# A change to a kernel

A Trainium2 kernel in Tile for eight cores. Each change is traced through the code before it is run; then its result is given, and at the end why.

## The inputs

From the reference program:

~~~python
kernel_name = 'mk_decoder_preln_d1_seqx_r8_ae37d6'
~~~

The reference program's inputs, by name, type and shape, before any split over the cores:

~~~text
x: bfloat16 [32, 64, 512]
ctx_4096: bfloat16 [32, 64, 512]
L0_attn_qkv_w: bfloat16 [12288, 512]
L0_attn_out_w: bfloat16 [512, 4096]
L0_attn_gate_w: bfloat16 [4096, 512]
L0_attn_norm_w: bfloat16 [4096]
L0_xattn_Wq: bfloat16 [64, 64]
L0_xattn_bq: bfloat16 [64]
L0_xattn_Wk: bfloat16 [64, 64]
L0_xattn_bk: bfloat16 [64]
L0_xattn_Wv: bfloat16 [64, 64]
L0_xattn_bv: bfloat16 [64]
L0_ffn_identity: bfloat16 [512, 512]
~~~

## The kernel

This version passes the check below.

~~~python
from contextlib import ExitStack
import ml_dtypes
import numpy as np
import concourse.bass as bass
import concourse.tile as tile
from concourse import mybir
BF = mybir.dt.bfloat16
F32 = mybir.dt.float32
ALU = mybir.AluOpType
ACT = mybir.ActivationFunctionType
AX = mybir.AxisListType
GROUPS = [list(range(8))]
ALL = ("core_a", "core_b", "hbm")
NJ = 4
NH = 4
def input_shard_spec():
    return {
        "L0_attn_qkv_w": (ALL, None),
        "L0_attn_gate_w": (ALL, None),
        "L0_attn_out_w": (None, ALL),
        "L0_attn_norm_w": (ALL,),
    }
def _constants():
    heads, layer, n_layers = 32, 1, 32
    base = 1.0 / 2.0 ** (8.0 / heads)
    factor = 1.0 - layer / (n_layers - 1 + 1e-5) + 1e-5
    slope = base ** (np.arange(heads) + 1.0) * factor
    p = np.arange(128)
    same = (p[:, None] // 64) == (p[None, :] // 64)
    diff = p[None, :] - p[:, None]
    keep = same & (diff >= 0)
    mask = np.where(keep[None], np.exp(-slope[:, None, None] * np.maximum(diff, 0)[None]), 0.0)
    mask = mask.reshape(8, NH, 128, 128).transpose(0, 2, 1, 3).reshape(8, 128, NH * 128)
    ident = np.eye(128)
    sel = np.zeros((128, 4, 64))
    for t in range(4):
        for c in range(16):
            sel[c::16, t, 4 * c + t] = 1.0
    twice = np.concatenate([np.eye(128)[:, :64], np.eye(128)[:, :64]], axis=1)
    common = np.concatenate([ident, sel.reshape(128, 256), twice], axis=1)
    return mask.astype(ml_dtypes.bfloat16), common.astype(ml_dtypes.bfloat16)
def kernel(tc, ins, outs):
    nc = tc.nc
    mask_np, common_np = _constants()
    mask_d = nc.inline_tensor(mask_np, name="decay_mask")
    common_d = nc.inline_tensor(common_np, name="ident_sel")
    x, ctx = ins["x"], ins["ctx_4096"]
    qkvw, gw, ow = ins["L0_attn_qkv_w"], ins["L0_attn_gate_w"], ins["L0_attn_out_w"]
    with ExitStack() as es:
        P = es.enter_context(tc.sbuf_pool(name="const", bufs=1))
        W = es.enter_context(tc.sbuf_pool(name="work", bufs=3))
        S = es.enter_context(tc.sbuf_pool(name="small", bufs=4))
        PS = es.enter_context(tc.psum_pool(name="psum", bufs=2))
        es.enter_context(nc.allow_non_contiguous_dma(reason="small parameter vectors"))
        ET = mybir.EngineType
        es.enter_context(tc.manual_schedule(engines={ET.PE, ET.Activation, ET.DVE, ET.SP}))
        common = P.tile([128, 512], BF, name="common")
        ident = common[:, 0:128]
        sel = common[:, 128:384].rearrange("p (t c) -> p t c", t=4)
        twice = common[0:64, 384:512]
        ctxs = P.tile([64, 4, 512], BF, name="ctxs")
        wqk = P.tile([64, 192], BF, name="wqk")
        bqk = P.tile([64, 3], BF, name="bqk")
        uf = P.tile([64, 1], F32, name="uf")
        bvf = P.tile([128, 1], F32, name="bvf")
        bvrow = P.tile([1, 64], BF, name="bvrow")
        xs = [P.tile([128, 4, 512], BF, name=f"xs{j}") for j in range(NJ)]
        xT = [P.tile([128, 4, 4, 128], BF, name=f"xT{j}") for j in range(NJ)]
        wqkT = P.tile([128, 4, 4, 256], BF, name="wqkT")
        wvT = P.tile([128, 4, 512], BF, name="wvT")
        gT = P.tile([128, 4, 512], BF, name="gT")
        oT = P.tile([128, 4, 512], BF, name="oT")
        iT = P.tile([128, 4, 512], BF, name="iT")
        nw = P.tile([128, 4], BF, name="nw")
        nwf = P.tile([128, 4], F32, name="nwf")
        mask = P.tile([128, 4, 128], BF, name="mask")
        xres = P.tile([128, 3, 512], BF, name="xres")
        ones = P.tile([128, 128], BF, name="ones")
        avg = P.tile([128, 128], BF, name="avg")
        mhalf = P.tile([128, 4], F32, name="mhalf")
        amat = P.tile([64, 64], BF, name="amat")
        wvp = P.tile([64, 64], BF, name="wvp")
        wvD = P.tile([128, 128], BF, name="wvD")
        PT = [P.tile([128, 4, 4, 128], BF, name=f"PT{j}") for j in range(NJ)]
        recv01 = P.tile([128, 514], BF, name="recv01")
        recv2 = P.tile([64, 514], BF, name="recv2")
        recv3 = P.tile([128, 4, 514], BF, name="recv3")
        gath01 = P.tile([128, 8, 512], BF, name="gath01")
        gath2 = P.tile([64, 8, 512], BF, name="gath2")
        gath3 = [P.tile([64, 8, 256], BF, name=f"gath3{h}") for h in range(2)]
        res01 = P.tile([128, 512], BF, name="res01")
        res2 = P.tile([64, 512], BF, name="res2")
        res3 = [P.tile([64, 256], BF, name=f"res3{h}") for h in range(2)]
        part = {}
        warm = P.tile([128, 512], BF, name="warm")
        xv = x.rearrange("(j t h) c f -> j (h c) t f", j=4, t=4, h=2)
        nc.scalar.dma_start(out=xs[0][:, 0:2], in_=xv[0][:, 0:2])
        nc.scalar.dma_start(out=xs[0][:, 2:4], in_=xv[0][:, 2:4])
        nc.scalar.dma_start(out=common[:], in_=common_d[:, :])
        nc.vector.memset(warm[:], 0.0)
        nc.vector.memset(ones[:], 1.0)
        nc.vector.memset(mhalf[:], -0.5)
        nc.vector.memset(avg[:], 1.0 / 512.0)
        nc.vector.memset(wvD[:], 0.0)
        nc.scalar.activation(out=nwf[:, 0:1], in_=mhalf[:, 0:1], func=ACT.Silu)
        for i in range(NH):
            nc.sync.dma_start_transpose(out=wvT[:, :, i * 128:(i + 1) * 128],
                                        in_=qkvw[i * 384 + 256:i * 384 + 384, :])
        for i in range(NH):
            nc.sync.dma_start_transpose(out=wqkT[:, :, i, :], in_=qkvw[i * 384:i * 384 + 256, :])
        nc.gpsimd.dma_start(out=mask[:], in_=mask_d[bass.ds(nc.gpsimd.partition_id(), 1), :, :].rearrange("o p (i n) -> (o p) i n", i=4))
        for k, n in enumerate(("L0_xattn_Wq", "L0_xattn_Wk", "L0_xattn_Wv")):
            nc.gpsimd.dma_start(out=wqk[:, k * 64:(k + 1) * 64], in_=ins[n][:, :])
        pid = nc.sync.partition_id()
        nc.sync.dma_start(out=ctxs[:], in_=ctx.rearrange("(j r) c f -> r c j f", j=4)[bass.ds(pid, 1)].rearrange("o c j f -> (o c) j f"))
        nc.sync.dma_start_transpose(out=gT[:], in_=gw[:, :])
        for k, n in enumerate(("L0_xattn_bq", "L0_xattn_bk", "L0_xattn_bv")):
            nc.sync.dma_start(out=bqk[:, k:k + 1], in_=ins[n].rearrange("(p o) -> p o", o=1))
        nc.sync.dma_start(out=xs[1][:], in_=xv[1])
        nc.sync.dma_start(out=nw[:], in_=ins["L0_attn_norm_w"].rearrange("(i p) -> p i", p=128))
        nc.sync.dma_start_transpose(out=oT[:], in_=ow[:, :])
        nc.sync.dma_start(out=xs[2][:], in_=xv[2])
        nc.sync.dma_start(out=xs[3][:], in_=xv[3])
        nc.sync.dma_start_transpose(out=iT[:], in_=ins["L0_ffn_identity"][:, :])
        xrv = x.rearrange("(j r) c f -> r c j f", j=4)[bass.ds(pid, 1)].rearrange("o c j f -> (o c) j f")
        nc.sync.dma_start(out=xres[64:128, 0, :], in_=xrv[:, 1])
        nc.sync.dma_start(out=xres[0:64, 0, :], in_=xrv[:, 0])
        nc.sync.dma_start(out=xres[0:64, 1:3, :], in_=xrv[:, 2:4])
        def warm_up(n, tag="mm", bufs=4):
            ps = PS.tile([128, 512], F32, name="pw", tag=tag, bufs=bufs)
            for k in range(n):
                nc.tensor.matmul(ps[:], lhsT=warm[:, 0:128], rhs=warm[:], start=k == 0, stop=k == n - 1)
        def rstd_of(var_ap, n, p, eps, scale, tag):
            t = S.tile([p, n], F32, name=f"ve_{tag}", tag=f"ve_{tag}")
            nc.vector.tensor_scalar(out=t[:], in0=var_ap, scalar1=scale, scalar2=eps, op0=ALU.mult, op1=ALU.add)
            r = S.tile([p, n], F32, name=f"rs_{tag}", tag=f"rs_{tag}")
            nc.gpsimd.tensor_tensor(out=r[:], in0=t[:], in1=mhalf[0:p, 0:n], op=ALU.pow)
            return r
        lnr = {}
        def ln_stats(j, t0, n):
            mv = S.tile([128, n, 2], F32, name="mv", tag=f"mv{n}")
            st = S.tile([128, n, 6], F32, name="st", tag=f"st{n}")
            for t in range(n):
                nc.vector.bn_stats(out=st[:, t, :], in_=xs[j][:, t0 + t, :])
            for t in range(n):
                nc.vector.bn_aggr(out=mv[:, t, :], in_=st[:, t, :])
            r = rstd_of(mv[:, :, 1], n, 128, 1e-5, 1.0, f"x{n}")
            for t in range(n):
                lnr[j, t0 + t] = (mv[:, t, 0:1], r[:, t:t + 1])
        def ln_apply(j, t, dst):
            m, r = lnr[j, t]
            nc.vector.tensor_scalar(out=dst, in0=xs[j][:, t, :], scalar1=m, scalar2=r, op0=ALU.subtract, op1=ALU.mult)
        def ln_head(t):
            xn = W.tile([128, 512], BF, name="xn", bufs=2)
            ln_apply(0, t, xn[:])
            ps = PS.tile([128, 4, 128], BF, name="pxT", tag="sa", bufs=2)
            for k in range(4):
                nc.tensor.transpose(ps[:, k, :], xn[:, k * 128:(k + 1) * 128], ident)
            nc.scalar.copy(out=xT[0][:, t], in_=ps[:])
        xn4 = {}
        def ln_rows(j, t):
            if t == 0:
                xn4[j] = W.tile([128, 4, 512], BF, name="prob", tag="prob", bufs=2)
            ln_apply(j, t, xn4[j][:, t, :])
            if t == 3:
                nc.sync.dma_start_transpose(out=xT[j][:].rearrange("p t k n -> p (t k) n"),
                                            in_=xn4[j][:].rearrange("p t f -> p (t f)"))
        def xattn_setup():
            tp = PS.tile([64, 132], F32, name="tp", tag="p2", bufs=2)
            nc.tensor.matmul(tp[:, 0:64], lhsT=wqk[:, 0:64], rhs=wqk[:, 64:128], start=True, stop=True)
            nc.tensor.matmul(tp[:, 64:128], lhsT=wqk[:, 128:192], rhs=twice[:, 0:64], start=True, stop=True)
            nc.tensor.matmul(tp[:, 128:129], lhsT=wqk[:, 64:128], rhs=bqk[:, 0:1], start=True, stop=True)
            nc.vector.tensor_copy(out=amat[:], in_=tp[:, 0:64])
            nc.vector.tensor_copy(out=wvp[:], in_=tp[:, 64:128])
            nc.vector.tensor_copy(out=uf[:], in_=tp[:, 128:129])
        def xattn_setup2():
            tp = PS.tile([128, 132], F32, name="tp2", tag="p2", bufs=2)
            nc.tensor.matmul(tp[:, 0:64], lhsT=twice, rhs=wvp[:], start=True, stop=True)
            nc.tensor.matmul(tp[:, 64:65], lhsT=twice, rhs=bqk[:, 2:3], start=True, stop=True)
            nc.tensor.matmul(tp[0:1, 66:130], lhsT=bqk[:, 2:3], rhs=twice[:, 0:64], start=True, stop=True)
            for h in range(2):
                nc.vector.tensor_copy(out=wvD[h * 64:(h + 1) * 64, h * 64:(h + 1) * 64], in_=tp[h * 64:(h + 1) * 64, 0:64])
            nc.vector.tensor_copy(out=bvf[:], in_=tp[:, 64:65])
            nc.vector.tensor_copy(out=bvrow[:], in_=tp[0:1, 66:130])
        qk, prob = {}, {}
        def xattn_qk(j):
            q = W.tile([64, 512], BF, name="xq", bufs=2)
            ps = PS.tile([64, 512], F32, name="pqk", tag="p2", bufs=2)
            nc.tensor.matmul(ps[:], lhsT=amat[:], rhs=ctxs[:, j, :], start=True, stop=True)
            nc.vector.tensor_scalar(out=q[:], in0=ps[:], scalar1=uf[:], scalar2=None, op0=ALU.add)
            qk[j] = q
        def xattn_r(j, t):
            q = qk[j]
            if t == 0:
                prob[j] = (W.tile([128, 4, 512], BF, name="prob", tag="prob", bufs=2),
                           S.tile([128, 4], F32, name="psums"), S.tile([128, 4], F32, name="nmax"))
            pr, sm, nm = prob[j]
            ps = PS.tile([128, 512], F32, name="pR", tag="p2", bufs=2)
            nc.tensor.matmul(ps[:], lhsT=q[:, t * 128:(t + 1) * 128], rhs=ctxs[:, j, :], start=True, stop=True)
            nc.vector.tensor_reduce(out=nm[:, t:t + 1], in_=ps[:], axis=AX.X, op=ALU.max, negate=True)
            nc.scalar.activation(out=pr[:, t, :], in_=ps[:], func=ACT.Exp, bias=nm[:, t:t + 1], accum_out=sm[:, t:t + 1])
        def xattn_scale(j):
            pr, sm, nm = prob[j]
            rc = S.tile([128, 4], F32, name="prec")
            nc.vector.reciprocal(out=rc[:], in_=sm[:])
            for t in range(4):
                nc.vector.tensor_scalar(out=pr[:, t, :], in0=pr[:, t, :], scalar1=rc[:, t:t + 1], scalar2=None, op0=ALU.mult)
            nc.sync.dma_start_transpose(out=PT[j][:].rearrange("p t k n -> p (t k) n"),
                                        in_=pr[:].rearrange("p t f -> p (t f)"))
        qT, kT, gS, vS, GT, SQ, ST = {}, {}, {}, {}, {}, {}, {}
        def proj(j, lhs, func, scale, tag):
            ps = PS.tile([128, 512], F32, name="pj", tag="mm", bufs=4)
            for kk in range(4):
                nc.tensor.matmul(ps[:], lhsT=lhs[:, kk, :], rhs=xT[j][:, :, kk, :], start=kk == 0, stop=kk == 3)
            o = W.tile([128, 512], BF, name=f"o{tag}", tag=f"o{tag}", bufs=4 if tag == "g" else 3)
            nc.scalar.activation(out=o[:], in_=ps[:], func=func, scale=scale)
            return o
        def unit_qk(j, i):
            qT[j, i] = proj(j, wqkT[:, :, i, 0:128], ACT.Silu, 1.0, "q")
            kT[j, i] = proj(j, wqkT[:, :, i, 128:256], ACT.Silu, 1.0, "k")
        def unit_g(j, i):
            gS[j, i] = proj(j, gT[:, :, i * 128:(i + 1) * 128], ACT.Tanh, 0.5, "g")
        def unit_v(j, t):
            ps = PS.tile([128, 512], F32, name="pv", tag="mm", bufs=4)
            for kk in range(4):
                nc.tensor.matmul(ps[:], lhsT=xT[j][:, t, kk, :], rhs=wvT[:, kk, :], start=kk == 0, stop=kk == 3)
            o = W.tile([128, 512], BF, name="ov", bufs=7)
            nc.scalar.activation(out=o[:], in_=ps[:], func=ACT.Silu)
            vS[j, t] = o
        def unit_s(j, i):
            ps = PS.tile([128, 4, 128], F32, name="pS", tag="sa")
            for t in range(4):
                sl = slice(t * 128, (t + 1) * 128)
                nc.tensor.matmul(ps[:, t, :], lhsT=kT[j, i][:, sl], rhs=qT[j, i][:, sl], start=True, stop=True)
            o = W.tile([128, 4, 128], BF, name="oS", bufs=4)
            nc.vector.tensor_tensor(out=o[:], in0=ps[:], in1=mask[:, i:i + 1, :].to_broadcast([128, 4, 128]), op=ALU.mult)
            ST[j, i] = o
        def unit_t(j, i):
            ps = PS.tile([128, 512], F32, name="pA", tag="sa")
            for t in range(4):
                nc.tensor.matmul(ps[:, t * 128:(t + 1) * 128], lhsT=vS[j, t][:, i * 128:(i + 1) * 128],
                                 rhs=ST[j, i][:, t, :], start=True, stop=True)
            g = W.tile([128, 512], BF, name="GT", bufs=6)
            sq = W.tile([128, 512], BF, name="SQ", bufs=4)
            nc.vector.scalar_tensor_tensor(out=g[:], in0=gS[j, i][:], scalar=1.0, in1=ps[:], op0=ALU.add, op1=ALU.mult)
            nc.scalar.activation(out=sq[:], in_=ps[:], func=ACT.Square)
            GT[j, i], SQ[j, i] = g, sq
        psO = {}
        def unit_o(j, t, heads=range(NH)):
            if 0 in heads:
                psO[j, t] = PS.tile([128, 512], F32, name="pO", tag="mm", bufs=4)
            ps = psO[j, t]
            for i in heads:
                nc.tensor.matmul(ps[:], lhsT=GT[j, i][:].rearrange("p (n t) -> p t n", t=4)[:, t, :], rhs=oT[:, i, :],
                                 start=i == 0, stop=i == NH - 1)
            if NH - 1 in heads:
                if j < NJ - 1 or t % 2:
                    nc.scalar.copy(out=part[j][:, t, 0:512], in_=ps[:])
                else:
                    nc.vector.tensor_copy(out=part[j][:, t, 0:512], in_=ps[:])
        def unit_ohead(j, i):
            for t in range(4):
                unit_o(j, t, (i,))
        def unit_ss(j):
            nc.vector.memset(part[j][:, :, 513:514], 0.0)
            ps = PS.tile([128, 4, 2], F32, name="pSS", tag="sa")
            for t in range(4):
                for i in range(NH):
                    nc.tensor.matmul(ps[:, t, 0:1], lhsT=SQ[j, i][:].rearrange("p (n t) -> p t n", t=4)[:, t, :], rhs=ones[:, 0:1],
                                     start=i == 0, stop=i == NH - 1)
            nc.vector.tensor_copy(out=part[j][:, :, 512:513], in_=ps[:, :, 0:1])
        cc = [None]
        def reduce_to(j, dst):
            with tc.collective(replica_groups=GROUPS, shared_outs=[dst], shared_ins=[part[j][:]], sems=1) as c:
                inc = c.remote_dma_broadcast_einops(dst, part[j][:], remote_sem=c.sems[0],
                                                    reduce="R (S c) t f -> S (c t) f", op=ALU.add)
                c.wait_inc(c.sems[0], inc, acquire=[dst], acquire_for_writing=[part[j][:]])
        def open_last():
            cc[0] = es.enter_context(tc.collective(
                replica_groups=GROUPS, shared_outs=[t[:] for t in (recv3, gath2, *gath3)], sems=4))
        def exchange():
            c = cc[0]
            inc = c.remote_dma_broadcast_einops(recv3[:], part[3][:], remote_sem=c.sems[0],
                                                rearrange="R (S c) t f -> S (R c) t f")
            c.wait_inc(c.sems[0], inc, acquire=[recv3[:]])
        def gather(c, sem, dst, src):
            inc = c.remote_dma_broadcast_einops(dst, src, remote_sem=sem, repeat="R p f -> S p R f")
            c.wait_inc(sem, inc, acquire=[dst])
        ov = outs[0].rearrange("(j r) c f -> j c r f", j=NJ)
        def store(eng, j, src, sl=slice(0, 512)):
            eng.dma_start(out=ov[j][:, :, sl], in_=src)
        class Rows:
            pass
        def stats(src, n, tag):
            st = S.tile([n, 6], F32, name=f"st_{tag}", tag=f"st_{tag}")
            mv = S.tile([n, 2], F32, name=f"mv_{tag}", tag=f"mv_{tag}")
            nc.vector.bn_stats(out=st[:], in_=src)
            nc.vector.bn_aggr(out=mv[:], in_=st[:])
            return mv, rstd_of(mv[:, 1:2], 1, n, 1e-5, 1.0, tag)
        def transposed(src, n, tag):
            ps = PS.tile([128, 4, n], BF, name="psT", tag="p2", bufs=2)
            for t in range(4):
                nc.tensor.transpose(ps[:, t, :], src[:, t * 128:(t + 1) * 128], ident[0:n, 0:n])
            o = W.tile([128, 4, n], BF, name=tag, tag=f"{tag}{n}", bufs=1)
            nc.scalar.copy(out=o[:], in_=ps[:])
            return o
        def p2_x1(b):
            n = b.n
            rs = rstd_of(b.recv[:, 512:513], 1, n, 1e-5, 1.0 / 4096.0, f"s{n}")
            b.x1 = W.tile([n, 512], BF, name="x1", tag=f"x1{n}", bufs=1)
            nc.vector.scalar_tensor_tensor(out=b.x1[:], in0=b.recv[:, 0:512], scalar=rs[:], in1=b.xres, op0=ALU.mult, op1=ALU.add)
        def p2_tr1(b):
            b.x1T = transposed(b.x1, b.n, "x1T")
            b.mv1, b.r1 = stats(b.x1[:], b.n, f"y{b.n}")
        def p2_attn(b):
            ps = PS.tile([b.n, 512], F32, name="psX", tag="p2", bufs=2)
            for t in range(4):
                for h, j in enumerate(b.js):
                    nc.tensor.matmul(ps[h * 64:(h + 1) * 64, :], lhsT=b.x1T[:, t, h * 64:(h + 1) * 64],
                                     rhs=PT[j][:, :, t, :], start=t == 0, stop=t == 3)
            b.yn = W.tile([b.n, 512], BF, name="yn", tag=f"yn{b.n}", bufs=1)
            nc.vector.tensor_scalar(out=b.yn[:], in0=ps[:], scalar1=b.mv1[:, 0:1], scalar2=b.r1[:], op0=ALU.subtract, op1=ALU.mult)
        def p2_o(b):
            n = b.n
            ps = PS.tile([n, 512], F32, name="psV", tag="p2", bufs=2)
            nc.tensor.matmul(ps[:], lhsT=wvD[0:n, 0:n], rhs=b.yn[:], start=True, stop=True)
            b.x2 = W.tile([n, 512], BF, name="x2", tag=f"x2{n}", bufs=1)
            nc.vector.scalar_tensor_tensor(out=b.x2[:], in0=ps[:], scalar=bvf[0:n, :], in1=b.x1[:], op0=ALU.add, op1=ALU.add)
        def p2_tr2(b):
            b.x2T = transposed(b.x2, b.n, "x2T")
            b.mv2, b.r2 = stats(b.x2[:], b.n, f"z{b.n}")
        def p2_ffn(b):
            ps = PS.tile([b.n, 512], F32, name="psF", tag="p2", bufs=2)
            for t in range(4):
                nc.tensor.matmul(ps[:], lhsT=b.x2T[:, t, :], rhs=iT[:, t, :], start=t == 0, stop=t == 3)
            nc.vector.scalar_tensor_tensor(out=b.res[:], in0=ps[:], scalar=b.r2[:], in1=b.x2[:], op0=ALU.mult, op1=ALU.add)
        def p2_out01(b):
            with tc.collective(replica_groups=GROUPS, shared_outs=[gath01[:]], sems=1) as c:
                gather(c, c.sems[0], gath01[:], b.res[:])
            for h in range(2):
                store(nc.sync, h, gath01[h * 64:(h + 1) * 64])
        def p2_out2(b):
            gather(cc[0], cc[0].sems[1], gath2[:], b.res[:])
            store(nc.sync, 2, gath2[:])
        b01, b2 = Rows(), Rows()
        b01.n, b01.js, b01.recv, b01.xres, b01.res = 128, (0, 1), recv01, xres[:, 0, :], res01
        b2.n, b2.js, b2.recv, b2.xres, b2.res = 64, (2,), recv2, xres[0:64, 1, :], res2
        def tail():
            psS = PS.tile([64, 2], F32, name="psS", tag="p2", bufs=2)
            for t in range(4):
                nc.tensor.matmul(psS[:], lhsT=sel[:, t, :], rhs=recv3[:, t, 512:514], start=t == 0, stop=t == 3)
            ps = PS.tile([64, 512], F32, name="psY", tag="p2", bufs=2)
            for t in range(4):
                nc.tensor.matmul(ps[:], lhsT=sel[:, t, :], rhs=recv3[:, t, 0:512], start=t == 0, stop=t == 3)
            rs = rstd_of(psS[:, 0:1], 1, 64, 1e-5, 1.0 / 4096.0, "s64")
            x1 = W.tile([64, 512], BF, name="x1", tag="x164", bufs=1)
            nc.vector.scalar_tensor_tensor(out=x1[:], in0=ps[:], scalar=rs[:], in1=xres[0:64, 2, :], op0=ALU.mult, op1=ALU.add)
            warm_up(4)
            x1T = transposed(x1, 64, "x1T")
            mv1, r1 = stats(x1[:], 64, "y64")
            psX = PS.tile([64, 512], F32, name="psX2", tag="mm", bufs=4)
            nc.tensor.matmul(psX[:], lhsT=ident[0:64, 0:64], rhs=x1[:], start=True, stop=False)
            psT = PS.tile([128, 4, 64], F32, name="psX2T", tag="sa", bufs=2)
            psA = PS.tile([64, 512], F32, name="psX", tag="p2", bufs=2)
            for t in range(4):
                nc.tensor.matmul(psA[:], lhsT=x1T[:, t, :], rhs=PT[3][:, :, t, :], start=t == 0, stop=t == 3)
            yn = W.tile([64, 512], BF, name="yn", tag="yn64", bufs=1)
            nc.vector.tensor_scalar(out=yn[:], in0=psA[:], scalar1=mv1[:, 0:1], scalar2=r1[:], op0=ALU.subtract, op1=ALU.mult)
            warm_up(3)
            for t in range(4):
                sl = slice(t * 128, (t + 1) * 128)
                nc.tensor.matmul(psT[:, t, :], lhsT=ones[0:1, :], rhs=bvrow[:], start=True, stop=False)
                nc.tensor.matmul(psT[:, t, :], lhsT=x1[:, sl], rhs=ident[0:64, 0:64], start=False, stop=False)
                nc.tensor.matmul(psT[:, t, :], lhsT=yn[:, sl], rhs=wvD[0:64, 0:64], start=False, stop=True)
            nc.tensor.matmul(psX[:], lhsT=wvD[0:64, 0:64], rhs=yn[:], start=False, stop=True)
            x2T = W.tile([128, 4, 64], BF, name="x2T", tag="x2T64", bufs=1)
            nc.scalar.copy(out=x2T[:], in_=psT[:])
            mv2, r2 = stats(psX[:], 64, "z64")
            x2 = W.tile([64, 512], BF, name="x2", tag="x264", bufs=1)
            nc.scalar.activation(out=x2[:], in_=psX[:], func=ACT.Identity, bias=bvf[0:64, :])
            c = cc[0]
            for h in range(2):
                sl = slice(h * 256, (h + 1) * 256)
                psF = PS.tile([64, 256], F32, name="psF", tag="mm", bufs=4)
                for t in range(4):
                    nc.tensor.matmul(psF[:], lhsT=x2T[:, t, :], rhs=iT[:, t, sl], start=t == 0, stop=t == 3)
                nc.vector.scalar_tensor_tensor(out=res3[h][:], in0=psF[:], scalar=r2[:], in1=x2[:, sl], op0=ALU.mult, op1=ALU.add)
                gather(c, c.sems[2 + h], gath3[h][:], res3[h][:])
                store(nc.scalar if h == 0 else nc.sync, 3, gath3[h][:], sl)
        def weights_o():
            nc.vector.tensor_scalar(out=nwf[:], in0=nw[:], scalar1=0.5, scalar2=None, op0=ALU.mult)
            for i in range(NH):
                nc.vector.tensor_scalar(out=oT[:, i, :], in0=oT[:, i, :], scalar1=nwf[:, i:i + 1], scalar2=None, op0=ALU.mult)
        def ffn_setup():
            ps = PS.tile([128, 512], F32, name="psI", tag="p2", bufs=2)
            for t in range(4):
                nc.tensor.matmul(ps[:], lhsT=avg[:], rhs=iT[:, t, :], start=t == 0, stop=t == 3)
            for t in range(4):
                nc.vector.tensor_tensor(out=iT[:, t, :], in0=iT[:, t, :], in1=ps[:], op=ALU.subtract)
        side = {}
        def beside(key, fn, *a):
            side.setdefault(key, []).append((fn, a))
        def step(key, fn, *a):
            fn(*a)
            for f, b in side.get(key, ()):
                f(*b)
        beside((0, "Q1"), ln_stats, 1, 0, 4)
        beside((0, "Q1"), xattn_setup)
        beside((0, "Q2"), ln_rows, 1, 0)
        beside((0, "Q2"), ln_rows, 1, 1)
        beside((0, "Q3"), ln_rows, 1, 2)
        beside((0, "Q3"), ln_rows, 1, 3)
        beside((0, "Q2"), xattn_qk, 0)
        beside((0, "G0"), xattn_setup2)
        beside((0, "Q3"), xattn_qk, 1)
        for j in range(2):
            for n in range(8):
                beside((j, f"G{n // 2}"), xattn_r, 2 * j + n // 4, n % 4)
            beside((j, "G2"), xattn_scale, 2 * j)
            beside((j + 1, "V0"), xattn_scale, 2 * j + 1)
        beside((1, "V1"), weights_o)
        beside((1, "V1"), ln_stats, 2, 0, 4)
        beside((1, "V2"), ln_rows, 2, 0)
        beside((1, "V2"), ln_rows, 2, 1)
        beside((1, "V3"), ln_rows, 2, 2)
        beside((1, "V3"), ln_rows, 2, 3)
        beside((1, "O1"), ln_stats, 3, 0, 4)
        beside((1, "O2"), ln_rows, 3, 0)
        beside((1, "O2"), ln_rows, 3, 1)
        beside((1, "O3"), ln_rows, 3, 2)
        beside((1, "O3"), ln_rows, 3, 3)
        beside((1, "Q2"), xattn_qk, 2)
        beside((1, "Q3"), xattn_qk, 3)
        beside((2, "V1"), ffn_setup)
        beside((2, "V2"), reduce_to, 0, recv01[0:64, :])
        beside((2, "O3"), reduce_to, 1, recv01[64:128, :])
        for fn, key in zip((p2_x1, p2_tr1, p2_attn, p2_o, p2_tr2, p2_ffn, p2_out01),
                           ((2, "Q1"), (2, "Q2"), (2, "Q3"), (2, "G0"), (2, "G1"), (2, "G3"), (3, "V0"))):
            beside(key, fn, b01)
        beside((3, "O3"), reduce_to, 2, recv2[:])
        beside((3, "G0"), open_last)
        for fn, key in zip((p2_x1, p2_tr1, p2_attn, p2_o, p2_tr2, p2_ffn, p2_out2),
                           ((3, "G3"), (3, "Q0"), (3, "Q1"), (3, "Q2"), (3, "Q3"), (3, "H0"), (3, "H0"))):
            beside(key, fn, b2)
        warm_up(12)
        ln_stats(0, 0, 2)
        ln_head(0)
        ln_head(1)
        warm_up(2)
        step((0, "V0"), unit_v, 0, 0)
        ln_stats(0, 2, 2)
        ln_head(2)
        step((0, "V1"), unit_v, 0, 1)
        ln_head(3)
        step((0, "V2"), unit_v, 0, 2)
        step((0, "V3"), unit_v, 0, 3)
        for j in range(NJ):
            if j:
                for t in range(4):
                    step((j, f"V{t}"), unit_v, j, t)
                    if t == 0:
                        unit_t(j - 1, 3)
                part[j - 1] = W.tile([128, 4, 514], BF, name="part", bufs=2)
                for t in range(4):
                    if t == 2:
                        unit_ss(j - 1)
                    step((j, f"O{t}"), unit_o, j - 1, t)
            if j < NJ - 1:
                for i in range(NH):
                    step((j, f"Q{i}"), unit_qk, j, i)
                    if i:
                        unit_s(j, i - 1)
                for i in range(NH):
                    step((j, f"G{i}"), unit_g, j, i)
                    if i == 0:
                        unit_s(j, 3)
                    else:
                        unit_t(j, i - 1)
            else:
                for i in range(NH):
                    step((j, f"G{i}"), unit_g, j, i)
                for i in range(NH):
                    step((j, f"Q{i}"), unit_qk, j, i)
                    if i:
                        unit_s(j, i - 1)
                    if i > 1:
                        unit_t(j, i - 2)
        j = NJ - 1
        part[j] = W.tile([128, 4, 514], BF, name="part", bufs=2)
        step((j, "H0"), unit_ohead, j, 0)
        unit_s(j, 3)
        unit_t(j, 2)
        unit_ohead(j, 1)
        unit_t(j, 3)
        unit_ohead(j, 2)
        unit_ohead(j, 3)
        unit_ss(j)
        exchange()
        warm_up(8)
        tail()
~~~

## The check

Each version is built for the chip and then run in the instruction-level simulator with its race detector on. The run must end, and the outputs must be finite and agree with the reference within bounds. A version can fail by a data race, a semaphore race, a deadlock, NaN or inf, wrong values, a read of memory that it has not written, or a refusal by the build. The simulator fills memory that was never written with NaN and refuses most reads of bytes that still belong to an earlier tile. Tile gives a tile its slot at its first write; tiles of one tag take their slots in the order in which the code first writes them, while other ready work may be reordered; a deadlock over slots is found when the kernel is built. The race detector takes semaphore waits and drains, with what follows from them, as order. Queue order serves between TensorE's matmuls and transposes, except in the row-tile case below; on another engine it does not order a compute instruction's write after an earlier compute instruction's read, whatever the distance. It also counts as data races, when nothing orders them, two engines on one PSUM bank and 32-partition quadrant, reads included; two matmuls from different row tiles of one tiling mode into one bank and quadrant; and two Pool instructions in which different Q7 cores both read or both write the same 16 partitions, the cores being counted from each operand's start partition. A wait on an engine's compute instruction covers its earlier compute instructions. Most reads of SBUF or PSUM bytes last written under another tensor's name are refused, padding included.

## Change 1, to the kernel above

~~~diff
--- before.py
+++ after.py
@@ -94,12 +94,13 @@
         part = {}
         warm = P.tile([128, 512], BF, name="warm")
         xv = x.rearrange("(j t h) c f -> j (h c) t f", j=4, t=4, h=2)
-        nc.scalar.dma_start(out=xs[0][:, 0:2], in_=xv[0][:, 0:2])
+        nc.scalar.dma_start(out=xs[0][:, 0], in_=xv[0][:, 0])
+        nc.sync.dma_start(out=xs[0][:, 1], in_=xv[0][:, 1])
+        nc.gpsimd.dma_start(out=common[:, 0:128], in_=common_d[:, 0:128])
         nc.scalar.dma_start(out=xs[0][:, 2:4], in_=xv[0][:, 2:4])
-        nc.scalar.dma_start(out=common[:], in_=common_d[:, :])
         nc.vector.memset(warm[:], 0.0)
+        nc.vector.memset(mhalf[:], -0.5)
         nc.vector.memset(ones[:], 1.0)
-        nc.vector.memset(mhalf[:], -0.5)
         nc.vector.memset(avg[:], 1.0 / 512.0)
         nc.vector.memset(wvD[:], 0.0)
         nc.scalar.activation(out=nwf[:, 0:1], in_=mhalf[:, 0:1], func=ACT.Silu)
@@ -110,17 +111,18 @@
             nc.sync.dma_start_transpose(out=wqkT[:, :, i, :], in_=qkvw[i * 384:i * 384 + 256, :])
         nc.gpsimd.dma_start(out=mask[:], in_=mask_d[bass.ds(nc.gpsimd.partition_id(), 1), :, :].rearrange("o p (i n) -> (o p) i n", i=4))
         for k, n in enumerate(("L0_xattn_Wq", "L0_xattn_Wk", "L0_xattn_Wv")):
-            nc.gpsimd.dma_start(out=wqk[:, k * 64:(k + 1) * 64], in_=ins[n][:, :])
+            nc.scalar.dma_start(out=wqk[:, k * 64:(k + 1) * 64], in_=ins[n][:, :])
+        nc.scalar.dma_start(out=common[:, 128:512], in_=common_d[:, 128:512])
         pid = nc.sync.partition_id()
+        nc.sync.dma_start(out=xs[1][:], in_=xv[1])
         nc.sync.dma_start(out=ctxs[:], in_=ctx.rearrange("(j r) c f -> r c j f", j=4)[bass.ds(pid, 1)].rearrange("o c j f -> (o c) j f"))
+        for k, n in ((0, "L0_xattn_bq"), (2, "L0_xattn_bv")):
+            nc.sync.dma_start(out=bqk[:, k:k + 1], in_=ins[n].rearrange("(p o) -> p o", o=1))
         nc.sync.dma_start_transpose(out=gT[:], in_=gw[:, :])
-        for k, n in enumerate(("L0_xattn_bq", "L0_xattn_bk", "L0_xattn_bv")):
-            nc.sync.dma_start(out=bqk[:, k:k + 1], in_=ins[n].rearrange("(p o) -> p o", o=1))
-        nc.sync.dma_start(out=xs[1][:], in_=xv[1])
+        nc.sync.dma_start(out=xs[2][:], in_=xv[2])
         nc.sync.dma_start(out=nw[:], in_=ins["L0_attn_norm_w"].rearrange("(i p) -> p i", p=128))
+        nc.sync.dma_start(out=xs[3][:], in_=xv[3])
         nc.sync.dma_start_transpose(out=oT[:], in_=ow[:, :])
-        nc.sync.dma_start(out=xs[2][:], in_=xv[2])
-        nc.sync.dma_start(out=xs[3][:], in_=xv[3])
         nc.sync.dma_start_transpose(out=iT[:], in_=ins["L0_ffn_identity"][:, :])
         xrv = x.rearrange("(j r) c f -> r c j f", j=4)[bass.ds(pid, 1)].rearrange("o c j f -> (o c) j f")
         nc.sync.dma_start(out=xres[64:128, 0, :], in_=xrv[:, 1])
@@ -160,7 +162,7 @@
         xn4 = {}
         def ln_rows(j, t):
             if t == 0:
-                xn4[j] = W.tile([128, 4, 512], BF, name="prob", tag="prob", bufs=2)
+                xn4[j] = W.tile([128, 4, 512], BF, name="xn4", bufs=2)
             ln_apply(j, t, xn4[j][:, t, :])
             if t == 3:
                 nc.sync.dma_start_transpose(out=xT[j][:].rearrange("p t k n -> p (t k) n"),
@@ -220,10 +222,22 @@
             kT[j, i] = proj(j, wqkT[:, :, i, 128:256], ACT.Silu, 1.0, "k")
         def unit_g(j, i):
             gS[j, i] = proj(j, gT[:, :, i * 128:(i + 1) * 128], ACT.Tanh, 0.5, "g")
+        psV = {}
+        def v_half(j, t, h):
+            if h == 0:
+                psV[j, t] = PS.tile([128, 512], F32, name="pv", tag="mm", bufs=4)
+            sl = slice(h * 256, (h + 1) * 256)
+            for kk in range(4):
+                nc.tensor.matmul(psV[j, t][:, sl], lhsT=xT[j][:, t, kk, :], rhs=wvT[:, kk, sl], start=kk == 0, stop=kk == 3)
+            if h == 1:
+                v_done(j, t)
         def unit_v(j, t):
-            ps = PS.tile([128, 512], F32, name="pv", tag="mm", bufs=4)
+            psV[j, t] = PS.tile([128, 512], F32, name="pv", tag="mm", bufs=4)
             for kk in range(4):
-                nc.tensor.matmul(ps[:], lhsT=xT[j][:, t, kk, :], rhs=wvT[:, kk, :], start=kk == 0, stop=kk == 3)
+                nc.tensor.matmul(psV[j, t][:], lhsT=xT[j][:, t, kk, :], rhs=wvT[:, kk, :], start=kk == 0, stop=kk == 3)
+            v_done(j, t)
+        def v_done(j, t):
+            ps = psV[j, t]
             o = W.tile([128, 512], BF, name="ov", bufs=7)
             nc.scalar.activation(out=o[:], in_=ps[:], func=ACT.Silu)
             vS[j, t] = o
@@ -254,7 +268,7 @@
                 nc.tensor.matmul(ps[:], lhsT=GT[j, i][:].rearrange("p (n t) -> p t n", t=4)[:, t, :], rhs=oT[:, i, :],
                                  start=i == 0, stop=i == NH - 1)
             if NH - 1 in heads:
-                if j < NJ - 1 or t % 2:
+                if j in (1, 2) or t % 2:
                     nc.scalar.copy(out=part[j][:, t, 0:512], in_=ps[:])
                 else:
                     nc.vector.tensor_copy(out=part[j][:, t, 0:512], in_=ps[:])
@@ -404,53 +418,52 @@
             fn(*a)
             for f, b in side.get(key, ()):
                 f(*b)
-        beside((0, "Q1"), ln_stats, 1, 0, 4)
+        beside((0, "Q0"), ln_stats, 1, 0, 4)
         beside((0, "Q1"), xattn_setup)
-        beside((0, "Q2"), ln_rows, 1, 0)
-        beside((0, "Q2"), ln_rows, 1, 1)
-        beside((0, "Q3"), ln_rows, 1, 2)
-        beside((0, "Q3"), ln_rows, 1, 3)
-        beside((0, "Q2"), xattn_qk, 0)
-        beside((0, "G0"), xattn_setup2)
-        beside((0, "Q3"), xattn_qk, 1)
-        for j in range(2):
-            for n in range(8):
-                beside((j, f"G{n // 2}"), xattn_r, 2 * j + n // 4, n % 4)
-            beside((j, "G2"), xattn_scale, 2 * j)
-            beside((j + 1, "V0"), xattn_scale, 2 * j + 1)
+        for t in range(4):
+            beside((0, f"Q{1 + t // 2}"), ln_rows, 1, t)
+        beside((0, "Q3"), xattn_setup2)
+        beside((0, "Q3"), xattn_qk, 0)
+        beside((0, "G0"), xattn_qk, 1)
+        rs = [(j, t) for j in range(4) for t in range(4)]
+        slots = [(0, "G1")] * 2 + [(0, "G2")] * 2 + [(0, "G3")] * 2
+        slots += [(1, "G0")] * 2 + [(1, f"O{t}") for t in (0, 0, 1, 1, 2, 2, 3, 3)]
+        for (j, t), key in zip(rs, slots):
+            beside(key, xattn_r, j, t)
+            if t == 3:
+                beside(key, xattn_scale, j)
+        beside((0, "G2"), ln_stats, 2, 0, 4)
+        for t in range(4):
+            beside((0, "G3") if t < 2 else (1, "V0"), ln_rows, 2, t)
         beside((1, "V1"), weights_o)
-        beside((1, "V1"), ln_stats, 2, 0, 4)
-        beside((1, "V2"), ln_rows, 2, 0)
-        beside((1, "V2"), ln_rows, 2, 1)
-        beside((1, "V3"), ln_rows, 2, 2)
-        beside((1, "V3"), ln_rows, 2, 3)
-        beside((1, "O1"), ln_stats, 3, 0, 4)
-        beside((1, "O2"), ln_rows, 3, 0)
-        beside((1, "O2"), ln_rows, 3, 1)
-        beside((1, "O3"), ln_rows, 3, 2)
-        beside((1, "O3"), ln_rows, 3, 3)
-        beside((1, "Q2"), xattn_qk, 2)
+        beside((1, "V2"), ln_stats, 3, 0, 4)
+        for t in range(4):
+            beside((1, f"Q{t // 2}"), ln_rows, 3, t)
+        beside((1, "Q1"), xattn_qk, 2)
         beside((1, "Q3"), xattn_qk, 3)
-        beside((2, "V1"), ffn_setup)
         beside((2, "V2"), reduce_to, 0, recv01[0:64, :])
         beside((2, "O3"), reduce_to, 1, recv01[64:128, :])
+        beside((2, "Q0"), ffn_setup)
         for fn, key in zip((p2_x1, p2_tr1, p2_attn, p2_o, p2_tr2, p2_ffn, p2_out01),
-                           ((2, "Q1"), (2, "Q2"), (2, "Q3"), (2, "G0"), (2, "G1"), (2, "G3"), (3, "V0"))):
+                           ((2, "Q3"), (2, "G0"), (2, "G1"), (2, "G2"), (2, "G3"), (3, "V1"), (3, "V2"))):
             beside(key, fn, b01)
         beside((3, "O3"), reduce_to, 2, recv2[:])
         beside((3, "G0"), open_last)
         for fn, key in zip((p2_x1, p2_tr1, p2_attn, p2_o, p2_tr2, p2_ffn, p2_out2),
-                           ((3, "G3"), (3, "Q0"), (3, "Q1"), (3, "Q2"), (3, "Q3"), (3, "H0"), (3, "H0"))):
+                           ((3, "G3"), (3, "Q1"), (3, "Q2"), (3, "Q3"), (3, "H0"), (3, "H1"), (3, "H1"))):
             beside(key, fn, b2)
-        warm_up(12)
-        ln_stats(0, 0, 2)
+        warm_up(10)
+        ln_stats(0, 0, 1)
+        ln_stats(0, 1, 1)
         ln_head(0)
+        ln_stats(0, 2, 1)
         ln_head(1)
-        warm_up(2)
-        step((0, "V0"), unit_v, 0, 0)
-        ln_stats(0, 2, 2)
+        v_half(0, 0, 0)
+        ln_stats(0, 3, 1)
+        v_half(0, 1, 0)
         ln_head(2)
-        step((0, "V1"), unit_v, 0, 1)
+        v_half(0, 0, 1)
+        v_half(0, 1, 1)
         ln_head(3)
         step((0, "V2"), unit_v, 0, 2)
         step((0, "V3"), unit_v, 0, 3)
@@ -461,6 +474,7 @@
                     if t == 0:
                         unit_t(j - 1, 3)
                 part[j - 1] = W.tile([128, 4, 514], BF, name="part", bufs=2)
+            if j > 1:
                 for t in range(4):
                     if t == 2:
                         unit_ss(j - 1)
@@ -476,6 +490,10 @@
                         unit_s(j, 3)
                     else:
                         unit_t(j, i - 1)
+                    if j == 1:
+                        if i == 0:
+                            unit_ss(0)
+                        step((j, f"O{i}"), unit_o, 0, i)
             else:
                 for i in range(NH):
                     step((j, f"G{i}"), unit_g, j, i)
@@ -490,7 +508,7 @@
         step((j, "H0"), unit_ohead, j, 0)
         unit_s(j, 3)
         unit_t(j, 2)
-        unit_ohead(j, 1)
+        step((j, "H1"), unit_ohead, j, 1)
         unit_t(j, 3)
         unit_ohead(j, 2)
         unit_ohead(j, 3)
~~~

### Trace

1. Hunks, in order.
- Loads: `xs[0]` rows 0 and 1 are split over scalar and sync, `common` into columns 0:128 (gpsimd) and 128:512 (scalar). `wqk` goes to scalar, xs[1..3] move earlier, and the `bk` load is dropped.
- `xn4` leaves tag `prob` for its own tag with 2 buffers.
- `v_half`/`v_done` split a `pv` bank by columns.
- The `unit_o` copy for j=0, even t, goes to VectorE.
- The `beside` table is rebuilt: stats, rows, `xattn_qk`, `xattn_r`, `ffn_setup` and the p2 keys move.
- The opening uses `ln_stats(0, t, 1)`.
- `unit_o(0, ·)` and `unit_ss(0)` move into the G phase of j=1. `H1` becomes a step.

2. Is the unloaded column of `bqk` read? Column 1 was `bk`. The readers are `rhs=bqk[:, 0:1]`, `rhs=bqk[:, 2:3]` and `lhsT=bqk[:, 2:3]`. Only columns 0 and 2 are read, and both are still loaded. `common` columns 0:128 and 128:512 together cover all 512, and `sel` and `twice` lie in the second piece. `xs[0][:, 0]`, `[:, 1]` and `[:, 2:4]` cover all four rows.

3. Space: `xn4` adds 2 × 4096 = 8192 bytes per partition. Constants sum to about 119 KB. The work pool sums to about 70 KB (prob 8192, xn4 8192, ov 7168, GT 6144, part 8224 and the rest). About 189 KB stands against the 208 KiB that the Trainium skill's SBUF page gives as usable. It fits with a wide margin.

4. `v_half`: `psV[0,0]` gets columns 0:256 with `start=kk == 0`, then columns 256:512 start a second group in the same bank. By the Trainium skill's PSUM page a first matmul clears the bits of the whole bank but not the data. The first half is already complete by then, since its four matmuls precede in TensorE order, so nothing later accumulates into it. `psV[0,0]` and `psV[0,1]` are separate tiles of `mm` (4 buffers). The values stand.

5. `ln_stats(0, t, 1)`: tags `mv1`, `st1`, `ve_x1` and `rs_x1` have 4 buffers and get four calls. Each `lnr[0, t]` is set before `ln_head(t)`: statistics 0 and 1 come before head 0, 2 before head 1, and 3 before head 2. No entry is missing.

6. `GT` has 6 buffers. In j=1 the seventh tile is `unit_t(1, 2)`, in the slot of GT[0,0], and its last reader is `unit_o(0, 3)`, written just afterwards at `(1, "O3")`. Does VectorE blocking there stop TensorE? TensorE next runs `unit_o(0, 3)`. Its `mm` slot is freed by earlier ScalarE work or by the VectorE copy for O2, which is earlier on VectorE. `unit_o(0, 3)` therefore proceeds and VectorE is released. `SQ` tile 5 is written at i=1, after `unit_ss(0)` at i=0. Neither tag closes a cycle.

7. `xattn_r` keys: `slots` has 6 + 2 + 8 = 16 entries for 16 pairs. Indices 0–1 give (0,0),(0,1) at (0,G1); 2–3 give (0,2),(0,3) at (0,G2); 4–5 give (1,0),(1,1) at (0,G3). Indices 6–7 give (1,2),(1,3) at (1,G0). The rest are rows of 2 and 3 at (1,O0) to (1,O3). All keys are stepped.

8. `xq` has `bufs=2`. Tile 0 is written at (0,Q3), tile 1 at (0,G0), tile 2 at (1,Q1) and tile 3 at (1,Q3). Tile 2 takes tile 0's slot, whose last reader is `xattn_r(0,3)` at (0,G2); that is earlier. Tile 3 needs tile 1's slot. Who reads tile 1 last? `lhsT=q[:, t * 128:(t + 1) * 128]` in `xattn_r(1,3)`, at (1,G0). For j=1 the Q loop runs wholly before the G loop, so the last reader is written after tile 3's first write. The write `nc.vector.tensor_scalar(out=q[:], in0=ps[:], ...)` must wait for work later in the code.

9. Can TensorE reach that reader while VectorE waits? `tc.manual_schedule(engines={ET.PE, ET.Activation, ET.DVE, ET.SP})` names TensorE and VectorE, so by its name their instructions keep the written order. TensorE order from (1,Q3):
- the `pqk` matmul of `xattn_qk(3)` takes `p2` slot A;
- `unit_s(1,2)` takes an `sa` slot, the older ones having been read by earlier VectorE work;
- `proj` for G0 uses `mm`, drained by ScalarE;
- `xattn_r(1,2)` takes `p2` slot B;
- `xattn_r(1,3)` needs a third `p2` tile, and `bufs=2`.

Slot A is released only by the `tensor_scalar` that writes tile 3, which is waiting. Slot B is released only after `nc.vector.tensor_reduce(out=nm[:, t:t + 1], in_=ps[:], ...)` and the Exp. That reduce lies behind the waiting `tensor_scalar` on VectorE, and the Exp needs `nm`. So `xattn_r(1,3)` waits for A or B, both wait for VectorE, and VectorE waits for `xattn_r(1,3)`. The cycle is closed.

10. Does any freedom break it? Only `xq` slot 1 could serve tile 3, since slot 0 holds tile 2, whose readers start at (1,O0). Letting the reduce pass ahead of the `tensor_scalar` would break the cycle, but that needs VectorE to leave the written order. Before the change, `xattn_r(1, ·)` stood at (0,G2) and (0,G3), ahead of (1,Q3).

11. Remaining places. `xn4` tile 3 at (1,Q0) reuses tile 1's slot, whose transpose was issued at j=0. `prob` tile 2 at (1,O0) reuses tile 0's slot, after `xattn_scale(0)` at (0,G2). `part[0]` is created at j=1 before `unit_ss(0)`. `ffn_setup` at (2,Q0) precedes `p2_ffn` at (3,V1). `p2_x1` at (2,Q3) follows both reductions into `recv01`. No second fault appears.

12. Weighing: the one fault is the slot cycle between `xq` tile 3, `p2` slots A and B, and `xattn_r(1,3)`. It holds on any schedule that keeps TensorE and VectorE in written order, and it is met while slots are assigned, before any run. The forecast is a deadlock over slots, found when the kernel is built.

Verdict before the run: it deadlocks (chance of passing: 4 in 100).

### Result

The version deadlocked.

~~~text
concourse.bass_interp.DeadlockException: Deadlock detected!
Tile xq_681 (needed by I-684, InstTensorScalarPtr from kernel.py::192) is waiting for a slot of tag 'xq' (without tag= or offset=, a tile's tag is its name) of pool 'work' (bufs=2); all of that tag's slots are held by xq_428, xq_635.
Tile pR_703 (needed by I-704, InstMatmult from kernel.py::201) is waiting for a slot of tag 'p2' of pool 'psum' (bufs=2); all of that tag's slots are held by pR_699, pqk_682.
If the tiles on a line above must be live at the same time, raise bufs= for their tag or give some of them another tag.
Core 0, ins I-691, InstTensorTensor from kernel.py::250 deadlocked waiting for instruction I-684, InstTensorScalarPtr from kernel.py::192 to start in instruction I-691
Core 0, ins I-701, InstTensorReduce from kernel.py::202 deadlocked waiting for instruction I-691, InstTensorTensor from kernel.py::250 to start in instruction I-701
Core 0, ins I-702, InstActivation from kernel.py::203 deadlocked waiting for instruction I-701, InstTensorReduce from kernel.py::202 to complete in instruction I-702
Core 0, ins I-705, InstTensorReduce from kernel.py::202 deadlocked waiting for instruction I-704, InstMatmult from kernel.py::201 to complete in instruction I-705
Core 0, ins I-705, InstTensorReduce from kernel.py::202 deadlocked waiting for instruction I-701, InstTensorReduce from kernel.py::202 to start in instruction I-705
Core 0, ins I-706, InstActivation from kernel.py::203 deadlocked waiting for instruction I-705, InstTensorReduce from kernel.py::202 to complete in instruction I-706
Core 0, ins I-706, InstActivation from kernel.py::203 deadlocked waiting for instruction I-702, InstActivation from kernel.py::203 to start in instruction I-706
Core 0, ins I-708, InstReciprocal from kernel.py::207 deadlocked waiting for instruction I-702, InstActivation from kernel.py::203 to complete in instruction I-708
[cut]
~~~

## Trying a fix

Steps 8 and 9 found it. `xq_681` is tile 3, held off by tile 1 (`xq_428`) and tile 2 (`xq_635`); I-684 is its write. `pR_703` is `xattn_r(1,3)`, whose I-704 waits behind slots A (`pqk_682`) and B (`pR_699`). A third `xq` slot breaks the cycle.

~~~diff
--- before.py
+++ after.py
@@ -187,5 +187,5 @@
         qk, prob = {}, {}
         def xattn_qk(j):
-            q = W.tile([64, 512], BF, name="xq", bufs=2)
+            q = W.tile([64, 512], BF, name="xq", bufs=3)
             ps = PS.tile([64, 512], F32, name="pqk", tag="p2", bufs=2)
             nc.tensor.matmul(ps[:], lhsT=amat[:], rhs=ctxs[:, j, :], start=True, stop=True)
~~~

Tile 2 gets the new slot and tile 3 that of tile 0, last read in `xattn_r(0,3)`, before (1,Q3). The cost is 1024 bytes per partition, about 190 KB in all against 208 KiB. The main remaining risk is the tight `GT` reuse at (1,G3): its VectorE write waits for `unit_o(0,3)`, which needs only slots already drained. A second fault hidden behind this build failure is possible, but none appears. Chance of passing: 84 in 100.

The patched version passed the check.

The run confirms that the third `xq` slot removes the build deadlock and that no second fault shows in the check; the patched version was not run on a chip. The patch cures the fault. It gives up 1024 bytes per partition and no part of the change. Moving `xattn_qk` of 3 to the key `(1, "G0")`, whose list already holds both `xattn_r` calls, would also put the readers first; no run tested that.

## Why change 1 failed

The rule is the check's: a tile takes its slot at its first write, and where a tag is full that write waits for the last reader of a holder. Written order protected the two `xq` slots before the change: `xattn_r(1, ·)` ran at (0,G2) and (0,G3), ahead of the fourth tile's write at (1,Q3).

On a chip. The build stops while the instructions are being ordered, so no program exists and nothing reaches a chip.

The trace in hindsight. The forecast was right. Step 9 decided it, with step 8 supplying the tile whose last reader comes later.

Step 9 took the fixed engine order from the name `manual_schedule`, which is partly a guess. The message's "to start" waits between VectorE instructions bear it out.

The patched version differs from the failing one only in the `bufs` of `xq`. It passed, so the check met none of the other faults that steps 2 to 7 and step 11 looked for.

To carry over. When a change moves a tile's last readers later, or a later tile's first write earlier, list that tag's first writes and see whether the write that needs the slot now precedes them. If it does, check whether those readers, or work ahead of them on their in-order engine, need a slot or a result that the blocked instruction, or work behind it on its in-order engine, must give.
